# A change to a kernel

A Trainium2 kernel in raw Bass. Each change is traced through the code before it is run; then its result is given, and at the end why.

## The inputs

From the reference program:

~~~python
kernel_name = 'mk_dlrm_tower_d1_rec_r8_ad3c55'
~~~

The reference program's inputs, by name, type and shape:

~~~text
dense_ctx: float32 [2048, 16]
ids: int32 [2048, 39]
tbl_0: float32 [125000, 16]
tbl_1: float32 [1250, 16]
tbl_2: float32 [1250, 16]
tbl_3: float32 [1000, 16]
tbl_4: float32 [12500, 16]
tbl_5: float32 [1250, 16]
tbl_6: float32 [1000, 16]
tbl_7: float32 [125000, 16]
tbl_8: float32 [12500, 16]
tbl_9: float32 [1250, 16]
tbl_10: float32 [12500, 16]
tbl_11: float32 [125000, 16]
tbl_12: float32 [125000, 16]
tbl_13: float32 [12500, 16]
tbl_14: float32 [12500, 16]
tbl_15: float32 [1000, 16]
tbl_16: float32 [125000, 16]
tbl_17: float32 [125000, 16]
tbl_18: float32 [12500, 16]
tbl_19: float32 [125000, 16]
tbl_20: float32 [12500, 16]
tbl_21: float32 [1000, 16]
tbl_22: float32 [125000, 16]
tbl_23: float32 [12500, 16]
tbl_24: float32 [1000, 16]
tbl_25: float32 [1250, 16]
tbl_26: float32 [12500, 16]
tbl_27: float32 [1250, 16]
tbl_28: float32 [125000, 16]
tbl_29: float32 [12500, 16]
tbl_30: float32 [1000, 16]
tbl_31: float32 [12500, 16]
tbl_32: float32 [1250, 16]
tbl_33: float32 [1250, 16]
tbl_34: float32 [1000, 16]
tbl_35: float32 [12500, 16]
tbl_36: float32 [125000, 16]
tbl_37: float32 [1000, 16]
tbl_38: float32 [1000, 16]
W_top1: float32 [272, 512]
b_top1: float32 [512]
W_top2: float32 [512, 256]
b_top2: float32 [256]
W_top3: float32 [256, 1]
L0_rec_w0: float32 [39, 39, 128]
L0_rec_w1: float32 [39, 64, 128]
L0_rec_w2: float32 [39, 64, 128]
L0_rec_b0: float32 [128]
L0_rec_b1: float32 [128]
L0_rec_b2: float32 [128]
~~~

## The kernel

This version passes the check below.

~~~python
from contextlib import ExitStack
import concourse.bass as bass
from concourse import mybir
FP32 = mybir.dt.float32
FP32R = mybir.dt.float32r
I32 = mybir.dt.int32
ALU = mybir.AluOpType
ACT = mybir.ActivationFunctionType
B, F0, D = 2048, 39, 16
S = 128
HALF = S // 2
U1, U2, DENSE = 512, 256, 16
BT = B // 128
DQ = 4
SLOTS = BT * D // DQ
C = DQ * 128
HG, KG = 5, 4
NB0 = 7
STEPS = 20
PER_IT = 4 * STEPS
RING = 4
LAG = 3
CHUNKS = [(0, 0, 2, 2), (0, 2, 2, 2), (0, 4, 2, 2), (0, 6, 1, 1)]
for _layer in (1, 2):
    for _kg in range(KG):
        CHUNKS += [(_layer, _kg * HG, 3, 2), (_layer, _kg * HG + 3, 2, 1)]
LAST = {0: 3, 1: 11, 2: 19}
FIRST = {0: 0, 1: 4, 2: 12}
SPLIT_HG = (0, 1, 3)
FULL_HG = (2, 4)
MAX_SPLIT = 2
SUM_STEP = {0: LAST[0] + LAG + 1, 1: LAST[1] + LAG + 1, 2: LAST[2] + LAG + 1 - STEPS}
GATHERS = F0 // 3
SIDE_FIRST = 4
N_X = 1 + HG + 1
def pool_split(q, j):
    layer, _, _, ns = CHUNKS[j % STEPS]
    if layer == 0:
        return 1 if ns == 2 else 0
    if q == 3:
        return 1
    return 1 if ns == 1 or j % 4 == 0 else 0
def has_chunk(t):
    g, layer = t // STEPS, CHUNKS[t % STEPS][0]
    return t >= 0 and layer <= g < SLOTS + layer
def chunks(t):
    return sum(has_chunk(s) for s in range(t + 1))
def pool_subs(t):
    return sum(has_chunk(s) and pool_split(s // STEPS % 4, s % STEPS) > 0 for s in range(t + 1))
def dve_subs(t):
    return sum(has_chunk(s) and CHUNKS[s % STEPS][3] > pool_split(s // STEPS % 4, s % STEPS)
               for s in range(t + 1))
def column_of(t, layer):
    g, j = t // STEPS, t % STEPS
    if t < 0 or j != SUM_STEP[layer]:
        return None
    c = g - layer - (1 if layer == 2 else 0)
    return c if 0 <= c < SLOTS else None
def sums(t):
    return sum(column_of(s, layer) is not None for s in range(t + 1) for layer in range(3))
def later_sums(t):
    return sum((column_of(s, layer) or 0) % 4 > 0 for s in range(t + 1) for layer in range(3))
def lows(t):
    return sum(column_of(s, layer) is not None for s in range(t + 1) for layer in range(2))
def side_use(t):
    g, j = t // STEPS, t % STEPS
    if t < 0:
        return None
    if g + 1 < SLOTS and SIDE_FIRST <= j < SIDE_FIRST + N_X:
        return ("x", j - SIDE_FIRST)
    if g % 4 == 2 and 1 <= g // 4 <= BT and j in (13, 15, 17):
        return ("top", (j - 13) // 2)
    return None
def sides(t):
    return N_X + sum(side_use(s) is not None for s in range(t + 1))
TOP_DONE = 2 * STEPS + 17
N_LOADS = 5 + 4 + 6
_known = {}
def count(events, it, j):
    def at(n):
        key = (events, n, j)
        if key not in _known:
            _known[key] = events(PER_IT * n + j)
        return _known[key]
    if isinstance(it, int):
        return at(it)
    assert at(1) > 0
    each = at(2) - at(1)
    assert all(at(n) == at(1) + (n - 1) * each for n in range(2, BT - 1))
    return it * each + (at(1) - each)
def wait(engine, sem, value):
    if not isinstance(value, int) or value > 0:
        engine.wait_ge(sem, value)
def build(nc, ids, tables, dense_t, w0a, w0b, w1, w2, biases, wt1, wt1d, wt2, wt3, bt1, bt2,
          sel_in, ident_in, out):
    ctx = ExitStack()
    with ctx:
        def sb(name, shape, dt=FP32):
            return ctx.enter_context(nc.sbuf_tensor(name, shape, dt))
        def sem(name):
            return ctx.enter_context(nc.semaphore(name))
        ids_sb = sb("ids_sb", [128, F0], I32)
        emb = sb("emb", [128, F0 * D])
        emb_hl = sb("emb_hl", [128, 2, F0, D], FP32R)
        x_t = sb("x_t", [128, 2, C], FP32R)
        x_rep = sb("x_rep", [128, 4, HG, C])
        x_rep0 = sb("x_rep0", [128, 2, C])
        prod = sb("prod", [128, RING, 3, C])
        prod_h = sb("prod_h", [128, RING, MAX_SPLIT, C], FP32R)
        prod_l = sb("prod_l", [128, RING, MAX_SPLIT, C], FP32R)
        NS = len(SPLIT_HG)
        w0h = sb("w0h", [128, NB0, S], FP32R)
        w0l = sb("w0l", [128, NB0, S], FP32R)
        wh = {n: sb(f"w{n}h", [128, KG, NS, S], FP32R) for n in (1, 2)}
        wl = {n: sb(f"w{n}l", [128, KG, NS, S], FP32R) for n in (1, 2)}
        wf = {n: sb(f"w{n}f", [128, KG, HG - NS, S]) for n in (1, 2)}
        sel = sb("sel", [128, HG + 1 + NB0 + KG, 128], FP32R)
        SEL_X, SEL_ROT, SEL_K = 0, HG + 1, HG + 1 + NB0
        ident = sb("ident", [128, 128])
        bias = sb("bias", [128, 3])
        r = {n: sb(f"r{n}", [128, C]) for n in range(3)}
        xk = {n: sb(f"xk{n}", [128, 2, C], FP32R) for n in range(2)}
        half_sum = sb("half_sum", [128, 2, 128])
        dim_sum = sb("dim_sum", [128, 128])
        acc = {n: sb(f"acc{n}", [128, 128]) for n in range(3)}
        logits = {n: sb(f"logits{n}", [128, 128]) for n in range(3)}
        wt1_sb = sb("wt1_sb", [128, 3, U1])
        wt1d_sb = sb("wt1d_sb", [DENSE, U1])
        wt2_sb = sb("wt2_sb", [128, U1 // 128, U2])
        wt3_sb = sb("wt3_sb", [128, U2 // 128])
        bt1_sb = sb("bt1_sb", [128, U1 // 128])
        bt2_sb = sb("bt2_sb", [128, U2 // 128])
        dense_sb = sb("dense_sb", [DENSE, 128])
        h1 = sb("h1", [128, U1 // 128, 128])
        h2 = sb("h2", [128, U2 // 128, 128])
        y_sb = sb("y_sb", [1, 128])
        z = [ctx.enter_context(nc.psum_tensor(f"z{n}", [128, C], FP32)) for n in range(3)]
        rep = ctx.enter_context(nc.psum_tensor("rep", [128, 4, C], FP32))
        side = ctx.enter_context(nc.psum_tensor("side", [128, C], FP32))
        stage1 = prod[:, 0:2].rearrange("p r t c -> p (r t c)")[:, 0:KG * HG * S]
        stage2 = prod[:, 2:4].rearrange("p r t c -> p (r t c)")[:, 0:KG * HG * S]
        stage = {1: stage1.rearrange("p (k h s) -> p k h s", k=KG, h=HG),
                 2: stage2.rearrange("p (k h s) -> p k h s", k=KG, h=HG)}
        stage0 = x_rep[:, 3].rearrange("p t c -> p (t c)")
        stage0a = stage0[:, 0:NB0 * S]
        stage0b = stage0[:, NB0 * S:2 * NB0 * S]
        stage_sel = x_rep[:, 2].rearrange("p t c -> p (t c)")[:, 0:(SEL_K + KG) * 128]
        consts_in = sem("consts_in")
        weights_in = sem("weights_in")
        sel_ready = sem("sel_ready")
        w0_sum = sem("w0_sum")
        wh_ready = sem("wh_ready")
        wl_ready = sem("wl_ready")
        ids_in = sem("ids_in")
        gathered = sem("gathered")
        emb_h = sem("emb_h")
        emb_l = sem("emb_l")
        dense_in = sem("dense_in")
        selected = sem("selected")
        multiplied = sem("multiplied")
        rounded = sem("rounded")
        low_dve = sem("low_dve")
        low_pool = sem("low_pool")
        contracted = sem("contracted")
        side_ready = sem("side_ready")
        side_read = sem("side_read")
        layer_read = sem("layer_read")
        xk_low = sem("xk_low")
        summed = sem("summed")
        halved = sem("halved")
        quartered = sem("quartered")
        y_free = sem("y_free")
        block = ctx.enter_context(nc.Block())
        def each_iteration(engine, body):
            body(0, range(PER_IT))
            with engine.Fori(1, BT - 1) as it:
                body(it, range(PER_IT))
            body(BT - 1, range(PER_IT))
            body(BT, range(3 * STEPS))
        def absolute(it, j):
            return PER_IT * (it if isinstance(it, int) else 1) + j
        @block.sync
        def _(sp):
            sp.dma_start(ids_sb[:], ids[0:128, :]).then_inc(ids_in, 16)
            sp.dma_start(y_sb[:], dense_t[0:1, 0:128]).then_inc(y_free, 16)
            sp.dma_start(stage_sel, sel_in).then_inc(consts_in, 16)
            sp.dma_start(ident[:], ident_in).then_inc(consts_in, 16)
            loads = [(stage0a, w0a), (stage0b, w0b),
                     (stage1, w1.rearrange("p k h s -> p (k h s)")), (stage2, w2.rearrange("p k h s -> p (k h s)")),
                     (bias[:], biases)]
            for n, w in ((1, w1), (2, w2)):
                for i, hg in enumerate(FULL_HG):
                    loads.append((wf[n][:, :, i], w[:, :, hg]))
            loads += [(wt1_sb[:], wt1), (wt1d_sb[:], wt1d), (wt2_sb[:], wt2), (wt3_sb[:], wt3),
                      (bt1_sb[:], bt1), (bt2_sb[:], bt2)]
            for dst, src in loads:
                sp.dma_start(dst, src).then_inc(weights_in, 16)
            assert len(loads) == N_LOADS
            def next_ids(it):
                wait(sp, gathered, (it + 1) * (16 * F0))
                sp.dma_start(ids_sb[:], ids[bass.ds((it + 1) * 128, 128), :]).then_inc(ids_in, 16)
            def result(it):
                sp.wait_ge(side_read, count(sides, it, TOP_DONE - PER_IT))
                sp.dma_start(dense_sb[:], dense_t[:, bass.ds((it - 1) * 128, 128)]).then_inc(dense_in, 16)
                sp.wait_ge(side_read, count(sides, it, TOP_DONE))
                sp.dma_start(out[bass.ds(it - 1, 1), :], y_sb[:]).then_inc(y_free, 16)
            next_ids(0)
            with sp.Fori(1, BT - 1) as it:
                next_ids(it)
                result(it)
            result(BT - 1)
            result(BT)
            sp.wait_ge(y_free, 16 * (BT + 1))
        @block.gpsimd
        def _(pool):
            def lookup(f):
                nc.gpsimd.indirect_dma_start(
                    emb[:, f * D:(f + 1) * D], None, tables[f],
                    bass.IndirectOffsetOnAxis(ids_sb[:, f:f + 1], 0)).then_inc(gathered, 16)
            def low_part(it, j):
                t = absolute(it, j)
                q = t // STEPS % 4
                if not (has_chunk(t) and pool_split(q, j % STEPS)):
                    return
                n = CHUNKS[j % STEPS][3] - 1
                pool.wait_ge(rounded, count(chunks, it, j))
                nc.gpsimd.tensor_tensor(prod_l[:, j % RING, n], prod[:, j % RING, n],
                                        prod_h[:, j % RING, n].bitcast(FP32), ALU.subtract).then_inc(low_pool, 1)
            def add_up(it, j, layer):
                t = absolute(it, j)
                c = column_of(t, layer)
                if c is None:
                    return
                turn = count(sums, it, j)
                pool.wait_ge(layer_read, turn)
                wait(pool, summed, turn - 1)
                nc.gpsimd.tensor_tensor(half_sum[:].rearrange("p a b -> p (a b)"), r[layer][:, 0:256],
                                        r[layer][:, 256:512], ALU.add).then_inc(halved, 1)
                pool.wait_ge(halved, turn)
                if c % 4 == 0:
                    nc.gpsimd.tensor_tensor(acc[layer][:], half_sum[:, 0], half_sum[:, 1], ALU.add).then_inc(summed, 1)
                    return
                nc.gpsimd.tensor_tensor(dim_sum[:], half_sum[:, 0], half_sum[:, 1], ALU.add).then_inc(quartered, 1)
                pool.wait_ge(quartered, count(later_sums, it, j))
                if c % 4 < 3:
                    ins = nc.gpsimd.tensor_tensor(acc[layer][:], acc[layer][:], dim_sum[:], ALU.add)
                else:
                    wait(pool, side_read, count(sides, it, TOP_DONE - (0 if layer == 0 else PER_IT)))
                    ins = nc.gpsimd.tensor_tensor(logits[layer][:], acc[layer][:], dim_sum[:], ALU.add)
                ins.then_inc(summed, 1)
            def body(it, steps):
                for j in steps:
                    q, k = j // STEPS, j % STEPS
                    look_up = q < 3 and k < GATHERS and (not isinstance(it, int) or it < BT - 1)
                    if j == 0 and look_up:
                        pool.wait_ge(ids_in, (it + 2) * 16)
                        pool.wait_ge(emb_l, it + 1)
                    low_part(it, j)
                    if look_up:
                        lookup(q * GATHERS + k)
                    for layer in range(3):
                        add_up(it, j, layer)
            pool.wait_ge(ids_in, 16)
            for f in range(F0):
                lookup(f)
            each_iteration(pool, body)
        @block.scalar
        def _(act):
            def split_lookups(n):
                act.wait_ge(gathered, n * (16 * F0))
                nc.scalar.activation(emb_hl[:, 0].rearrange("p f d -> p (f d)"), emb[:], ACT.Copy).then_inc(emb_h, 1)
            def x_side(g, n, sides_done):
                act.wait_ge(side_ready, sides_done)
                if n == 0:
                    ins = nc.scalar.activation(x_t[0:2 * F0, g % 2], side[0:2 * F0, :], ACT.Copy)
                elif n <= HG:
                    ins = nc.scalar.activation(x_rep[:, g % 4, n - 1], side[:], ACT.Copy)
                else:
                    ins = nc.scalar.activation(x_rep0[:, g % 2], side[:], ACT.Copy)
                ins.then_inc(side_read, 1)
            def top_side(it, n, sides_done):
                act.wait_ge(side_ready, sides_done)
                if n == 0:
                    for m in range(U1 // 128):
                        ins = nc.scalar.activation(h1[:, m], side[:, m * 128:(m + 1) * 128], ACT.Relu,
                                                   bias=bt1_sb[:, m:m + 1])
                elif n == 1:
                    for m in range(U2 // 128):
                        ins = nc.scalar.activation(h2[:, m], side[:, m * 128:(m + 1) * 128], ACT.Relu,
                                                   bias=bt2_sb[:, m:m + 1])
                else:
                    act.wait_ge(y_free, it * 16)
                    ins = nc.scalar.activation(y_sb[:], side[0:1, 0:128], ACT.Copy)
                ins.then_inc(side_read, 1)
            def read_layer(it, j, layer):
                t = absolute(it, j)
                c = column_of(t, layer)
                if c is None:
                    return
                act.wait_ge(contracted, count(chunks, it, j - LAG - 1))
                wait(act, summed, count(sums, it, j - STEPS))
                if layer < 2:
                    wait(act, xk_low, count(lows, it, j - STEPS))
                ins = nc.scalar.activation(r[layer][:], z[layer][:], ACT.Relu, bias=bias[:, layer:layer + 1])
                if layer < 2:
                    p = slice(HALF, S) if layer == 0 else slice(0, HALF)
                    ins = nc.scalar.activation(xk[layer][p, c % 2], z[layer][p, :], ACT.Relu,
                                               bias=bias[p, layer:layer + 1])
                ins.then_inc(layer_read, 1)
            def body(it, steps):
                for j in steps:
                    t = absolute(it, j)
                    g = t // STEPS
                    if j == 3 * STEPS + 1 and (not isinstance(it, int) or it < BT - 1):
                        split_lookups(it + 2)
                    for layer in range(3):
                        read_layer(it, j, layer)
                    use = side_use(t)
                    if use and use[0] == "x":
                        x_side(g + 1, use[1], count(sides, it, j))
                    elif use:
                        top_side(it, use[1], count(sides, it, j))
                    if has_chunk(t):
                        ns = CHUNKS[j % STEPS][3]
                        act.wait_ge(multiplied, count(chunks, it, j))
                        nc.scalar.activation(prod_h[:, j % RING, 0:ns], prod[:, j % RING, 0:ns],
                                             ACT.Copy).then_inc(rounded, 1)
            act.wait_ge(w0_sum, 1)
            nc.scalar.activation(w0h[:].rearrange("p t s -> p (t s)"), stage0a, ACT.Copy).then_inc(wh_ready, 1)
            act.wait_ge(weights_in, 16 * N_LOADS)
            for n in (1, 2):
                for i, hg in enumerate(SPLIT_HG):
                    ins = nc.scalar.activation(wh[n][:, :, i], stage[n][:, :, hg], ACT.Copy)
                ins.then_inc(wh_ready, 1)
            split_lookups(1)
            for n in range(N_X):
                x_side(0, n, n + 1)
            each_iteration(act, body)
        @block.vector
        def _(dve):
            def split_lookups(n):
                dve.wait_ge(emb_h, n)
                nc.vector.tensor_tensor(emb_hl[:, 1].rearrange("p f d -> p (f d)"), emb[:],
                                        emb_hl[:, 0].rearrange("p f d -> p (f d)").bitcast(FP32),
                                        ALU.subtract).then_inc(emb_l, 1)
            def multiply(it, j):
                t = absolute(it, j)
                if not has_chunk(t):
                    return
                g, (layer, first, n, _) = t // STEPS, CHUNKS[j % STEPS]
                dst = prod[:, j % RING, 0:n]
                if layer == 0 and first == 0:
                    dve.wait_ge(side_read, count(sides, it, j - j % STEPS - 1))
                if layer == 0:
                    bank = first % 4
                    a = x_rep0[:, g % 2].unsqueeze(1).to_broadcast([128, n, C])
                    b = rep[:, bank:bank + n]
                else:
                    kg, hg = first // HG, first % HG
                    a = x_rep[:, (g - layer) % 4, hg:hg + n]
                    b = rep[:, kg].unsqueeze(1).to_broadcast([128, n, C])
                wait(dve, contracted, count(chunks, it, j - RING))
                dve.wait_ge(selected, count(chunks, it, j))
                nc.vector.tensor_tensor(dst, a, b, ALU.mult).then_inc(multiplied, 1)
            def low_part(it, j):
                t = absolute(it, j)
                if not has_chunk(t):
                    return
                ns = CHUNKS[j % STEPS][3]
                n = ns - pool_split(t // STEPS % 4, j % STEPS)
                if n == 0:
                    return
                dve.wait_ge(rounded, count(chunks, it, j))
                nc.vector.tensor_tensor(prod_l[:, j % RING, 0:n], prod[:, j % RING, 0:n],
                                        prod_h[:, j % RING, 0:n].bitcast(FP32), ALU.subtract).then_inc(low_dve, 1)
            def xk_low_part(it, j, layer):
                t = absolute(it, j)
                c = column_of(t, layer)
                if c is None:
                    return
                hi, lo = (slice(HALF, S), slice(0, HALF)) if layer == 0 else (slice(0, HALF), slice(HALF, S))
                dve.wait_ge(layer_read, count(sums, it, j))
                nc.vector.tensor_tensor(xk[layer][lo, c % 2], r[layer][hi], xk[layer][hi, c % 2].bitcast(FP32),
                                        ALU.subtract).then_inc(xk_low, 1)
            def body(it, steps):
                for j in steps:
                    multiply(it, j)
                    low_part(it, j - 1)
                    for layer in range(2):
                        xk_low_part(it, j, layer)
                    if j == 3 * STEPS + 2 and (not isinstance(it, int) or it < BT - 1):
                        split_lookups(it + 2)
            dve.wait_ge(consts_in, 32)
            nc.vector.tensor_copy(sel[:].rearrange("p t s -> p (t s)"), stage_sel).then_inc(sel_ready, 1)
            dve.wait_ge(weights_in, 16 * N_LOADS)
            nc.vector.tensor_tensor(stage0a, stage0a, stage0b, ALU.add).then_inc(w0_sum, 1)
            dve.wait_ge(w0_sum, 1)
            dve.wait_ge(wh_ready, 1)
            nc.vector.tensor_tensor(w0l[:].rearrange("p t s -> p (t s)"), stage0a,
                                    w0h[:].rearrange("p t s -> p (t s)").bitcast(FP32),
                                    ALU.subtract).then_inc(wl_ready, 1)
            for n in (1, 2):
                dve.wait_ge(wh_ready, n + 1)
                for i, hg in enumerate(SPLIT_HG):
                    ins = nc.vector.tensor_tensor(wl[n][:, :, i], stage[n][:, :, hg], wh[n][:, :, i].bitcast(FP32),
                                                  ALU.subtract)
                ins.then_inc(wl_ready, 1)
            split_lookups(1)
            dve.wait_ge(wl_ready, 3)
            each_iteration(dve, body)
        @block.tensor
        def _(pe):
            def x_side(g, n, sides_done):
                pe.wait_ge(side_read, sides_done - 1)
                if n == 0:
                    for i in range(DQ):
                        d = g % 4 * DQ + i
                        ins = nc.tensor.transpose(side[0:2 * F0, i * 128:(i + 1) * 128],
                                                  emb_hl[:, :, :, d].rearrange("p a f -> p (a f)").bitcast(FP32),
                                                  ident[:])
                else:
                    ins = nc.tensor.matmul(side[:], sel[0:2 * F0, SEL_X + n - 1], x_t[0:2 * F0, g % 2],
                                           start=True, stop=True)
                ins.then_inc(side_ready, 1)
            def top_side(it, n, sides_done):
                pe.wait_ge(side_read, sides_done - 1)
                if n == 0:
                    pe.wait_ge(dense_in, it * 16)
                    pe.wait_ge(summed, count(sums, it, 2 * STEPS + 12))
                    for m in range(U1 // 128):
                        o, cols = side[:, m * 128:(m + 1) * 128], slice(m * 128, (m + 1) * 128)
                        for n in range(3):
                            nc.tensor.matmul(o, wt1_sb[:, n, cols], logits[n][:], start=(n == 0), stop=False)
                        ins = nc.tensor.matmul(o, wt1d_sb[:, cols], dense_sb[:], start=False, stop=True)
                elif n == 1:
                    for m in range(U2 // 128):
                        for k in range(U1 // 128):
                            ins = nc.tensor.matmul(side[:, m * 128:(m + 1) * 128],
                                                   wt2_sb[:, k, m * 128:(m + 1) * 128], h1[:, k],
                                                   start=(k == 0), stop=(k == U1 // 128 - 1))
                else:
                    for k in range(U2 // 128):
                        ins = nc.tensor.matmul(side[0:1, 0:128], wt3_sb[:, k:k + 1], h2[:, k],
                                               start=(k == 0), stop=(k == U2 // 128 - 1))
                ins.then_inc(side_ready, 1)
            def select(it, j):
                t = absolute(it, j)
                if not has_chunk(t):
                    return
                g, (layer, first, n, _) = t // STEPS, CHUNKS[j % STEPS]
                if layer == 0:
                    if first == 0:
                        pe.wait_ge(side_read, count(sides, it, j - 1))
                    wait(pe, multiplied, count(chunks, it, j - 2))
                    for i in range(n):
                        ins = nc.tensor.matmul(rep[:, (first + i) % 4], sel[0:2 * F0, SEL_ROT + first + i],
                                               x_t[0:2 * F0, g % 2], start=True, stop=True)
                    ins.then_inc(selected, 1)
                elif first % HG == 0:
                    kg = first // HG
                    if kg == 0:
                        pe.wait_ge(xk_low, count(lows, it, j - j % STEPS - 1))
                    wait(pe, multiplied, count(chunks, it, j - 2))
                    nc.tensor.matmul(rep[:, kg], sel[:, SEL_K + kg], xk[layer - 1][:, (g - layer) % 2],
                                     start=True, stop=True).then_inc(selected, 2)
            def contract(it, j):
                t = absolute(it, j)
                if not has_chunk(t):
                    return
                layer, first, n, ns = CHUNKS[j % STEPS]
                k, place = j % STEPS, j % RING
                begin, end = k == FIRST[layer], k == LAST[layer]
                acc_z = z[layer][:]
                if begin:
                    wait(pe, layer_read, count(sums, it, j - k + SUM_STEP[layer] - (0 if layer == 2 else STEPS)))
                pe.wait_ge(multiplied, count(chunks, it, j))
                kg, hg = first // HG, first % HG
                for i in range(ns, n):
                    nc.tensor.matmul(acc_z, wf[layer][:, kg, FULL_HG.index(hg + i)], prod[:, place, i],
                                     start=begin and i == ns, stop=False)
                begin = begin and n == ns
                pe.wait_ge(rounded, count(chunks, it, j))
                if layer == 0:
                    w_high = [w0h[:, first + i] for i in range(ns)]
                    w_low = [w0l[:, first + i] for i in range(ns)]
                else:
                    w_high = [wh[layer][:, kg, SPLIT_HG.index(hg + i)] for i in range(ns)]
                    w_low = [wl[layer][:, kg, SPLIT_HG.index(hg + i)] for i in range(ns)]
                for i in range(ns):
                    nc.tensor.matmul(acc_z, w_high[i], prod_h[:, place, i], start=begin and i == 0, stop=False)
                    nc.tensor.matmul(acc_z, w_low[i], prod_h[:, place, i], start=False, stop=False)
                np_ = pool_split(t // STEPS % 4, k)
                if ns > np_:
                    pe.wait_ge(low_dve, count(dve_subs, it, j))
                for i in range(ns):
                    if np_ and i == ns - 1:
                        pe.wait_ge(low_pool, count(pool_subs, it, j))
                    ins = nc.tensor.matmul(acc_z, w_high[i], prod_l[:, place, i], start=False,
                                           stop=end and i == ns - 1)
                ins.then_inc(contracted, 1)
            def body(it, steps):
                for j in steps:
                    t = absolute(it, j)
                    select(it, j)
                    use = side_use(t)
                    if use and use[0] == "x":
                        if j == 3 * STEPS + SIDE_FIRST:
                            pe.wait_ge(emb_l, it + 2)
                        x_side(t // STEPS + 1, use[1], count(sides, it, j))
                    elif use:
                        top_side(it, use[1], count(sides, it, j))
                    contract(it, j - LAG)
            pe.wait_ge(consts_in, 32)
            pe.wait_ge(sel_ready, 1)
            pe.wait_ge(emb_l, 1)
            for n in range(N_X):
                if n == 0:
                    for i in range(DQ):
                        ins = nc.tensor.transpose(side[0:2 * F0, i * 128:(i + 1) * 128],
                                                  emb_hl[:, :, :, i].rearrange("p a f -> p (a f)").bitcast(FP32),
                                                  ident[:])
                    ins.then_inc(side_ready, 1)
                else:
                    x_side(0, n, n + 1)
            pe.wait_ge(weights_in, 16 * N_LOADS)
            pe.wait_ge(wl_ready, 3)
            each_iteration(pe, body)
def kernel(**inputs):
    import numpy as np
    import concourse.bacc as bacc
    from concourse.bass_utils import run_bass_kernel_spmd
    def a(name):
        return np.asarray(inputs[name])
    order0 = np.concatenate([np.arange(HALF, S), np.arange(0, HALF)])
    w0 = a("L0_rec_w0")[:, :, order0]
    w0a = np.zeros((128, NB0, S), w0.dtype)
    w0b = np.zeros((128, NB0, S), w0.dtype)
    n_sel = HG + 1 + NB0 + KG
    sel = np.zeros((128, n_sel, 128), np.float32)
    for tile in range(NB0):
        for jj in range(3):
            delta = 3 * tile + jj
            for h in range(F0):
                k, p = (h + delta) % F0, jj * F0 + h
                if delta <= F0 // 2:
                    w0a[p, tile] = w0[h, k]
                    if delta:
                        w0b[p, tile] = w0[k, h]
                sel[[k, F0 + k], HG + 1 + tile, p] = 1
                sel[[h, F0 + h], HG, p] = 1
    w12 = []
    for name in ("L0_rec_w1", "L0_rec_w2"):
        w = a(name)
        padded = np.zeros((HG * 8, HALF, S), w.dtype)
        padded[:F0] = w
        w12.append(padded.reshape(HG, 8, KG, 16, S).transpose(3, 1, 2, 0, 4).reshape(128, KG, HG, S))
    for p in range(128):
        for hg in range(HG):
            h = 8 * hg + p % 8
            if h < F0:
                sel[[h, F0 + h], hg, p] = 1
        for kg in range(KG):
            k = 16 * kg + p // 8
            sel[[k, HALF + k], HG + 1 + NB0 + kg, p] = 1
    wt1 = a("W_top1")
    wt1_layers = np.zeros((128, 3, U1), wt1.dtype)
    wt1_layers[:HALF, 0] = wt1[:HALF]
    wt1_layers[HALF:, 1] = wt1[HALF:S]
    wt1_layers[:, 2] = wt1[S:2 * S]
    arrays = {
        "ids": a("ids"),
        "dense_t": a("dense_ctx").T,
        "w0a": w0a.reshape(128, -1), "w0b": w0b.reshape(128, -1), "w1": w12[0], "w2": w12[1],
        "biases": np.stack([a("L0_rec_b0")[order0], a("L0_rec_b1"), a("L0_rec_b2")], axis=1),
        "wt1": wt1_layers,
        "wt1d": wt1[2 * S:],
        "wt2": a("W_top2").reshape(U1 // 128, 128, U2).transpose(1, 0, 2),
        "wt3": a("W_top3")[:, 0].reshape(U2 // 128, 128).T,
        "bt1": a("b_top1").reshape(U1 // 128, 128).T,
        "bt2": a("b_top2").reshape(U2 // 128, 128).T,
        "sel": sel.reshape(128, -1),
        "ident": np.eye(128, dtype=np.float32),
    }
    arrays.update({f"tbl_{f}": a(f"tbl_{f}") for f in range(F0)})
    arrays = {k: np.ascontiguousarray(v) for k, v in arrays.items()}
    nc = bacc.Bacc("TRN2", target_bir_lowering=False, num_devices=1)
    t = {k: nc.dram_tensor(f"in_{k}", v.shape, mybir.dt.from_np(v.dtype), kind="ExternalInput").ap()
         for k, v in arrays.items()}
    out = nc.dram_tensor("out", (BT, 128), FP32, kind="ExternalOutput").ap()
    build(nc, t["ids"], [t[f"tbl_{f}"] for f in range(F0)], t["dense_t"], t["w0a"], t["w0b"], t["w1"], t["w2"],
          t["biases"], t["wt1"], t["wt1d"], t["wt2"], t["wt3"], t["bt1"], t["bt2"], t["sel"], t["ident"], out)
    r = run_bass_kernel_spmd(nc, [{f"in_{k}": v for k, v in arrays.items()}], core_ids=[0])
    return r.results[0]["out"].reshape(B, 1)
~~~

## The check

Each version is built for the chip and then run in the instruction-level simulator with its race detector on. The run must end, and the outputs must be finite and agree with the reference within bounds. A version can fail by a data race, a semaphore race, a deadlock, NaN or inf, wrong values, a read of memory that it has not written, or a refusal by the build. The simulator fills memory that was never written with NaN and refuses most reads of bytes that still belong to an earlier tile.

## Change 1, to the kernel above

~~~diff
--- before.py
+++ after.py
@@ -31,8 +31,10 @@
 MAX_SPLIT = 2
 SUM_STEP = {0: LAST[0] + LAG + 1, 1: LAST[1] + LAG + 1, 2: LAST[2] + LAG + 1 - STEPS}
 GATHERS = F0 // 3
-SIDE_FIRST = 4
-N_X = 1 + HG + 1
+X_STEP = 3
+ROWS0 = 3 * F0
+X_ROWS = F0 + 3 * NB0
+X_LOADS = HG + 1 + NB0
 def pool_split(q, j):
     layer, _, _, ns = CHUNKS[j % STEPS]
     if layer == 0:
@@ -45,6 +47,8 @@
     return t >= 0 and layer <= g < SLOTS + layer
 def chunks(t):
     return sum(has_chunk(s) for s in range(t + 1))
+def selections(t):
+    return sum(has_chunk(s) and CHUNKS[s % STEPS][0] > 0 and CHUNKS[s % STEPS][1] % HG == 0 for s in range(t + 1))
 def pool_subs(t):
     return sum(has_chunk(s) and pool_split(s // STEPS % 4, s % STEPS) > 0 for s in range(t + 1))
 def dve_subs(t):
@@ -66,13 +70,13 @@
     g, j = t // STEPS, t % STEPS
     if t < 0:
         return None
-    if g + 1 < SLOTS and SIDE_FIRST <= j < SIDE_FIRST + N_X:
-        return ("x", j - SIDE_FIRST)
+    if g + 1 < SLOTS and j == X_STEP:
+        return "x"
     if g % 4 == 2 and 1 <= g // 4 <= BT and j in (13, 15, 17):
-        return ("top", (j - 13) // 2)
+        return (j - 13) // 2
     return None
 def sides(t):
-    return N_X + sum(side_use(s) is not None for s in range(t + 1))
+    return 1 + sum(side_use(s) is not None for s in range(t + 1))
 TOP_DONE = 2 * STEPS + 17
 N_LOADS = 5 + 4 + 6
 _known = {}
@@ -101,10 +105,11 @@
             return ctx.enter_context(nc.semaphore(name))
         ids_sb = sb("ids_sb", [128, F0], I32)
         emb = sb("emb", [128, F0 * D])
-        emb_hl = sb("emb_hl", [128, 2, F0, D], FP32R)
-        x_t = sb("x_t", [128, 2, C], FP32R)
+        emb_now = sb("emb_now", [128, F0, D])
+        x_t = sb("x_t", [2 * F0, C])
         x_rep = sb("x_rep", [128, 4, HG, C])
-        x_rep0 = sb("x_rep0", [128, 2, C])
+        x_rep0 = sb("x_rep0", [128, C])
+        x_rot = sb("x_rot", [128, NB0, C])
         prod = sb("prod", [128, RING, 3, C])
         prod_h = sb("prod_h", [128, RING, MAX_SPLIT, C], FP32R)
         prod_l = sb("prod_l", [128, RING, MAX_SPLIT, C], FP32R)
@@ -114,8 +119,7 @@
         wh = {n: sb(f"w{n}h", [128, KG, NS, S], FP32R) for n in (1, 2)}
         wl = {n: sb(f"w{n}l", [128, KG, NS, S], FP32R) for n in (1, 2)}
         wf = {n: sb(f"w{n}f", [128, KG, HG - NS, S]) for n in (1, 2)}
-        sel = sb("sel", [128, HG + 1 + NB0 + KG, 128], FP32R)
-        SEL_X, SEL_ROT, SEL_K = 0, HG + 1, HG + 1 + NB0
+        sel = sb("sel", [128, KG, 128], FP32R)
         ident = sb("ident", [128, 128])
         bias = sb("bias", [128, 3])
         r = {n: sb(f"r{n}", [128, C]) for n in range(3)}
@@ -144,7 +148,8 @@
         stage0 = x_rep[:, 3].rearrange("p t c -> p (t c)")
         stage0a = stage0[:, 0:NB0 * S]
         stage0b = stage0[:, NB0 * S:2 * NB0 * S]
-        stage_sel = x_rep[:, 2].rearrange("p t c -> p (t c)")[:, 0:(SEL_K + KG) * 128]
+        stage_sel = x_rep[:, 2, 0]
+        scratch = nc.dram_tensor("scratch", (X_ROWS, C), FP32, kind="Internal").ap()
         consts_in = sem("consts_in")
         weights_in = sem("weights_in")
         sel_ready = sem("sel_ready")
@@ -153,8 +158,10 @@
         wl_ready = sem("wl_ready")
         ids_in = sem("ids_in")
         gathered = sem("gathered")
-        emb_h = sem("emb_h")
-        emb_l = sem("emb_l")
+        emb_moved = sem("emb_moved")
+        x_out = sem("x_out")
+        x_in = sem("x_in")
+        pads = sem("pads")
         dense_in = sem("dense_in")
         selected = sem("selected")
         multiplied = sem("multiplied")
@@ -181,6 +188,26 @@
             return PER_IT * (it if isinstance(it, int) else 1) + j
         @block.sync
         def _(sp):
+            def values(*counts):
+                return [c if isinstance(c, int) else sp.snap(c) for c in counts]
+            def replicate(it, q, g):
+                n = it * 4 + (q + 1)
+                transposed, loaded, products, written = values(
+                    count(sides, it, q * STEPS + X_STEP), n * (16 * X_LOADS),
+                    count(chunks, it, q * STEPS + LAST[0]), n * 16 + 16)
+                sp.wait_ge(side_read, transposed)
+                wait(sp, x_in, loaded)
+                sp.dma_start(scratch, x_t[0:X_ROWS]).then_inc(x_out, 16)
+                wait(sp, multiplied, products)
+                sp.wait_ge(x_out, written)
+                for t in range(NB0):
+                    rows = scratch[3 * t:3 * t + F0]
+                    window = bass.AP(tensor=rows.tensor, offset=rows.offset, ap=[[C, F0], [C, 3], [1, C]])
+                    sp.dma_start(x_rot[0:ROWS0, t], window).then_inc(x_in, 16)
+                sp.dma_start(x_rep0[0:ROWS0], scratch[0:F0].unsqueeze(1).to_broadcast([F0, 3, C])).then_inc(x_in, 16)
+                for hg in range(HG):
+                    rows = scratch[8 * hg:8 * hg + 8].unsqueeze(0).to_broadcast([16, 8, C])
+                    sp.dma_start(x_rep[:, g, hg], rows).then_inc(x_in, 16)
             sp.dma_start(ids_sb[:], ids[0:128, :]).then_inc(ids_in, 16)
             sp.dma_start(y_sb[:], dense_t[0:1, 0:128]).then_inc(y_free, 16)
             sp.dma_start(stage_sel, sel_in).then_inc(consts_in, 16)
@@ -197,18 +224,32 @@
                 sp.dma_start(dst, src).then_inc(weights_in, 16)
             assert len(loads) == N_LOADS
             def next_ids(it):
-                wait(sp, gathered, (it + 1) * (16 * F0))
+                sp.wait_ge(gathered, (it + 1) * (16 * F0))
                 sp.dma_start(ids_sb[:], ids[bass.ds((it + 1) * 128, 128), :]).then_inc(ids_in, 16)
             def result(it):
                 sp.wait_ge(side_read, count(sides, it, TOP_DONE - PER_IT))
                 sp.dma_start(dense_sb[:], dense_t[:, bass.ds((it - 1) * 128, 128)]).then_inc(dense_in, 16)
                 sp.wait_ge(side_read, count(sides, it, TOP_DONE))
                 sp.dma_start(out[bass.ds(it - 1, 1), :], y_sb[:]).then_inc(y_free, 16)
+            sp.wait_ge(pads, 1)
+            sp.wait_ge(sel_ready, 1)
+            sp.wait_ge(wl_ready, 1)
+            replicate(0, -1, 0)
+            def body(it):
+                last = isinstance(it, int) and it == BT - 1
+                if not last:
+                    next_ids(it)
+                for q in range(3):
+                    replicate(it, q, q + 1)
+                result(it)
+                if not last:
+                    replicate(it, 3, 0)
             next_ids(0)
+            for q in range(4):
+                replicate(0, q, (q + 1) % 4)
             with sp.Fori(1, BT - 1) as it:
-                next_ids(it)
-                result(it)
-            result(BT - 1)
+                body(it)
+            body(BT - 1)
             result(BT)
             sp.wait_ge(y_free, 16 * (BT + 1))
         @block.gpsimd
@@ -254,7 +295,7 @@
                     look_up = q < 3 and k < GATHERS and (not isinstance(it, int) or it < BT - 1)
                     if j == 0 and look_up:
                         pool.wait_ge(ids_in, (it + 2) * 16)
-                        pool.wait_ge(emb_l, it + 1)
+                        pool.wait_ge(emb_moved, it + 1)
                     low_part(it, j)
                     if look_up:
                         lookup(q * GATHERS + k)
@@ -266,18 +307,13 @@
             each_iteration(pool, body)
         @block.scalar
         def _(act):
-            def split_lookups(n):
+            def move_lookups(n):
                 act.wait_ge(gathered, n * (16 * F0))
-                nc.scalar.activation(emb_hl[:, 0].rearrange("p f d -> p (f d)"), emb[:], ACT.Copy).then_inc(emb_h, 1)
-            def x_side(g, n, sides_done):
+                nc.scalar.activation(emb_now[:].rearrange("p f d -> p (f d)"), emb[:], ACT.Copy).then_inc(emb_moved, 1)
+            def x_side(it, n, sides_done):
+                wait(act, x_out, n * 16)
                 act.wait_ge(side_ready, sides_done)
-                if n == 0:
-                    ins = nc.scalar.activation(x_t[0:2 * F0, g % 2], side[0:2 * F0, :], ACT.Copy)
-                elif n <= HG:
-                    ins = nc.scalar.activation(x_rep[:, g % 4, n - 1], side[:], ACT.Copy)
-                else:
-                    ins = nc.scalar.activation(x_rep0[:, g % 2], side[:], ACT.Copy)
-                ins.then_inc(side_read, 1)
+                nc.scalar.activation(x_t[:], side[0:2 * F0, :], ACT.Copy).then_inc(side_read, 1)
             def top_side(it, n, sides_done):
                 act.wait_ge(side_ready, sides_done)
                 if n == 0:
@@ -312,14 +348,14 @@
                     t = absolute(it, j)
                     g = t // STEPS
                     if j == 3 * STEPS + 1 and (not isinstance(it, int) or it < BT - 1):
-                        split_lookups(it + 2)
+                        move_lookups(it + 2)
                     for layer in range(3):
                         read_layer(it, j, layer)
                     use = side_use(t)
-                    if use and use[0] == "x":
-                        x_side(g + 1, use[1], count(sides, it, j))
-                    elif use:
-                        top_side(it, use[1], count(sides, it, j))
+                    if use == "x":
+                        x_side(it, it * 4 + (g % 4 + 1), count(sides, it, j))
+                    elif use is not None:
+                        top_side(it, use, count(sides, it, j))
                     if has_chunk(t):
                         ns = CHUNKS[j % STEPS][3]
                         act.wait_ge(multiplied, count(chunks, it, j))
@@ -332,17 +368,11 @@
                 for i, hg in enumerate(SPLIT_HG):
                     ins = nc.scalar.activation(wh[n][:, :, i], stage[n][:, :, hg], ACT.Copy)
                 ins.then_inc(wh_ready, 1)
-            split_lookups(1)
-            for n in range(N_X):
-                x_side(0, n, n + 1)
+            move_lookups(1)
+            x_side(0, 0, 1)
             each_iteration(act, body)
         @block.vector
         def _(dve):
-            def split_lookups(n):
-                dve.wait_ge(emb_h, n)
-                nc.vector.tensor_tensor(emb_hl[:, 1].rearrange("p f d -> p (f d)"), emb[:],
-                                        emb_hl[:, 0].rearrange("p f d -> p (f d)").bitcast(FP32),
-                                        ALU.subtract).then_inc(emb_l, 1)
             def multiply(it, j):
                 t = absolute(it, j)
                 if not has_chunk(t):
@@ -350,17 +380,17 @@
                 g, (layer, first, n, _) = t // STEPS, CHUNKS[j % STEPS]
                 dst = prod[:, j % RING, 0:n]
                 if layer == 0 and first == 0:
-                    dve.wait_ge(side_read, count(sides, it, j - j % STEPS - 1))
+                    dve.wait_ge(x_in, (it * 4 + (g % 4 + 1)) * (16 * X_LOADS))
                 if layer == 0:
-                    bank = first % 4
-                    a = x_rep0[:, g % 2].unsqueeze(1).to_broadcast([128, n, C])
-                    b = rep[:, bank:bank + n]
+                    a = x_rep0[:].unsqueeze(1).to_broadcast([128, n, C])
+                    b = x_rot[:, first:first + n]
                 else:
                     kg, hg = first // HG, first % HG
                     a = x_rep[:, (g - layer) % 4, hg:hg + n]
                     b = rep[:, kg].unsqueeze(1).to_broadcast([128, n, C])
                 wait(dve, contracted, count(chunks, it, j - RING))
-                dve.wait_ge(selected, count(chunks, it, j))
+                if layer:
+                    dve.wait_ge(selected, count(selections, it, j))
                 nc.vector.tensor_tensor(dst, a, b, ALU.mult).then_inc(multiplied, 1)
             def low_part(it, j):
                 t = absolute(it, j)
@@ -388,8 +418,9 @@
                     low_part(it, j - 1)
                     for layer in range(2):
                         xk_low_part(it, j, layer)
-                    if j == 3 * STEPS + 2 and (not isinstance(it, int) or it < BT - 1):
-                        split_lookups(it + 2)
+            for t in (x_rep0[96:128], x_rot[96:128].rearrange("p t c -> p (t c)")):
+                ins = nc.vector.memset(t, 0.0)
+            ins.then_inc(pads, 1)
             dve.wait_ge(consts_in, 32)
             nc.vector.tensor_copy(sel[:].rearrange("p t s -> p (t s)"), stage_sel).then_inc(sel_ready, 1)
             dve.wait_ge(weights_in, 16 * N_LOADS)
@@ -405,22 +436,15 @@
                     ins = nc.vector.tensor_tensor(wl[n][:, :, i], stage[n][:, :, hg], wh[n][:, :, i].bitcast(FP32),
                                                   ALU.subtract)
                 ins.then_inc(wl_ready, 1)
-            split_lookups(1)
             dve.wait_ge(wl_ready, 3)
             each_iteration(dve, body)
         @block.tensor
         def _(pe):
-            def x_side(g, n, sides_done):
-                pe.wait_ge(side_read, sides_done - 1)
-                if n == 0:
-                    for i in range(DQ):
-                        d = g % 4 * DQ + i
-                        ins = nc.tensor.transpose(side[0:2 * F0, i * 128:(i + 1) * 128],
-                                                  emb_hl[:, :, :, d].rearrange("p a f -> p (a f)").bitcast(FP32),
-                                                  ident[:])
-                else:
-                    ins = nc.tensor.matmul(side[:], sel[0:2 * F0, SEL_X + n - 1], x_t[0:2 * F0, g % 2],
-                                           start=True, stop=True)
+            def x_side(g, sides_done):
+                wait(pe, side_read, sides_done - 1)
+                for i in range(DQ):
+                    x = emb_now[:, :, g % 4 * DQ + i].unsqueeze(1).to_broadcast([128, 2, F0])
+                    ins = nc.tensor.transpose(side[0:2 * F0, i * 128:(i + 1) * 128], x, ident[:])
                 ins.then_inc(side_ready, 1)
             def top_side(it, n, sides_done):
                 pe.wait_ge(side_read, sides_done - 1)
@@ -448,21 +472,13 @@
                 if not has_chunk(t):
                     return
                 g, (layer, first, n, _) = t // STEPS, CHUNKS[j % STEPS]
-                if layer == 0:
-                    if first == 0:
-                        pe.wait_ge(side_read, count(sides, it, j - 1))
-                    wait(pe, multiplied, count(chunks, it, j - 2))
-                    for i in range(n):
-                        ins = nc.tensor.matmul(rep[:, (first + i) % 4], sel[0:2 * F0, SEL_ROT + first + i],
-                                               x_t[0:2 * F0, g % 2], start=True, stop=True)
-                    ins.then_inc(selected, 1)
-                elif first % HG == 0:
+                if layer and first % HG == 0:
                     kg = first // HG
                     if kg == 0:
                         pe.wait_ge(xk_low, count(lows, it, j - j % STEPS - 1))
                     wait(pe, multiplied, count(chunks, it, j - 2))
-                    nc.tensor.matmul(rep[:, kg], sel[:, SEL_K + kg], xk[layer - 1][:, (g - layer) % 2],
-                                     start=True, stop=True).then_inc(selected, 2)
+                    nc.tensor.matmul(rep[:, kg], sel[:, kg], xk[layer - 1][:, (g - layer) % 2],
+                                     start=True, stop=True).then_inc(selected, 1)
             def contract(it, j):
                 t = absolute(it, j)
                 if not has_chunk(t):
@@ -503,25 +519,17 @@
                     t = absolute(it, j)
                     select(it, j)
                     use = side_use(t)
-                    if use and use[0] == "x":
-                        if j == 3 * STEPS + SIDE_FIRST:
-                            pe.wait_ge(emb_l, it + 2)
-                        x_side(t // STEPS + 1, use[1], count(sides, it, j))
-                    elif use:
-                        top_side(it, use[1], count(sides, it, j))
+                    if use == "x":
+                        if j == 3 * STEPS + X_STEP:
+                            pe.wait_ge(emb_moved, it + 2)
+                        x_side(t // STEPS + 1, count(sides, it, j))
+                    elif use is not None:
+                        top_side(it, use, count(sides, it, j))
                     contract(it, j - LAG)
             pe.wait_ge(consts_in, 32)
             pe.wait_ge(sel_ready, 1)
-            pe.wait_ge(emb_l, 1)
-            for n in range(N_X):
-                if n == 0:
-                    for i in range(DQ):
-                        ins = nc.tensor.transpose(side[0:2 * F0, i * 128:(i + 1) * 128],
-                                                  emb_hl[:, :, :, i].rearrange("p a f -> p (a f)").bitcast(FP32),
-                                                  ident[:])
-                    ins.then_inc(side_ready, 1)
-                else:
-                    x_side(0, n, n + 1)
+            pe.wait_ge(emb_moved, 1)
+            x_side(0, 1)
             pe.wait_ge(weights_in, 16 * N_LOADS)
             pe.wait_ge(wl_ready, 3)
             each_iteration(pe, body)
@@ -535,19 +543,16 @@
     w0 = a("L0_rec_w0")[:, :, order0]
     w0a = np.zeros((128, NB0, S), w0.dtype)
     w0b = np.zeros((128, NB0, S), w0.dtype)
-    n_sel = HG + 1 + NB0 + KG
-    sel = np.zeros((128, n_sel, 128), np.float32)
+    sel = np.zeros((128, KG, 128), np.float32)
     for tile in range(NB0):
         for jj in range(3):
             delta = 3 * tile + jj
             for h in range(F0):
-                k, p = (h + delta) % F0, jj * F0 + h
+                k, p = (h + delta) % F0, 3 * h + jj
                 if delta <= F0 // 2:
                     w0a[p, tile] = w0[h, k]
                     if delta:
                         w0b[p, tile] = w0[k, h]
-                sel[[k, F0 + k], HG + 1 + tile, p] = 1
-                sel[[h, F0 + h], HG, p] = 1
     w12 = []
     for name in ("L0_rec_w1", "L0_rec_w2"):
         w = a(name)
@@ -555,13 +560,9 @@
         padded[:F0] = w
         w12.append(padded.reshape(HG, 8, KG, 16, S).transpose(3, 1, 2, 0, 4).reshape(128, KG, HG, S))
     for p in range(128):
-        for hg in range(HG):
-            h = 8 * hg + p % 8
-            if h < F0:
-                sel[[h, F0 + h], hg, p] = 1
         for kg in range(KG):
             k = 16 * kg + p // 8
-            sel[[k, HALF + k], HG + 1 + NB0 + kg, p] = 1
+            sel[[k, HALF + k], kg, p] = 1
     wt1 = a("W_top1")
     wt1_layers = np.zeros((128, 3, U1), wt1.dtype)
     wt1_layers[:HALF, 0] = wt1[:HALF]
~~~

### Trace

1. Hunks in order.
   - Constants: X_STEP=3, ROWS0=117, X_ROWS=39+21=60, X_LOADS=5+1+7=13. `selections` is new. `side_use` has one "x" per slot and tops 0/1/2. `sides` starts at 1.
   - Buffers: `emb_now`, one `x_t` [78,512], one `x_rep0`, new `x_rot`, `sel` cut to [128,4,128], DRAM `scratch` [60,512].
   - Semaphores: `emb_moved`, `x_out`, `x_in`, `pads`.
   - sync: `replicate` and a new order with next_ids and result.
   - Pool: waits on `emb_moved`.
   - Scalar: `move_lookups`, and one copy per slot.
   - Vector: waits on `x_in` and `selections`, memsets of the pads, no split.
   - Tensor: broadcast transposes, no layer-0 selection.
   - Host: w0 rows are p=3h+jj; the sel table holds K only.

2. Space. The changes are emb −2496, x_t −2048, x_rep0 −2048, x_rot +14336 and sel −6656 bytes, a net +1088. The sum over all SBUF tensors is about 199.8 thousand bytes. The Trainium skill's SBUF page gives roughly 208 KiB (212992) usable, so more than 13 KB remains.

3. Is the data layout right? The transpose input is x_f twice, so x_t row r holds x[r mod 39], r<78. `x_t[0:X_ROWS]` writes scratch rows 0..59. Window t reads row 3t+h+jj, at most 18+38+2=58. It lands on partition 3h+jj, holding x[(h+3t+jj) mod 39] as the host's `k` wants. `x_rep0` partition 3h+jj holds x_h. `x_rep` partition p holds row 8hg+p%8, at most 39. Row 39 is x_0, against zero-padded weights. The values agree.

4. Partitions 117..127 of x_rot and x_rep0: who writes them? The memsets of [96:128], zero, start on a legal quadrant. Their overlap with DMA rows 96..116 is ordered by `sp.wait_ge(pads, 1)`. Only the second memset increments, but VectorE is a strict FIFO, and the w0a/w0b rows there are zero. The first multiply is also reached through pads, the DMA and x_in. No NaN arises here.

5. Staging. `stage_sel = x_rep[:, 2, 0]` is 512 columns, which equals KG*128. It is read by the sel copy, then `sp.wait_ge(sel_ready, 1)`. stage0 lies in x_rep[:,3], is read by Scalar (wh_ready) and Vector (wl_ready), and is covered by `sp.wait_ge(wl_ready, 1)`. Replicas enter slot 2 or 3 only afterwards.

6. `replicate`, first trip (0,-1,0): n=0; sides(-17)=1; loaded 0 is skipped; products 0 is skipped; written=16. It issues 13 loads, so x_in becomes 208. Vector at step 0 waits (0+0+1)*208=208. This agrees.
   Trip (0,0,1): n=1, sides(3)=2, x_in≥208, x_out≥32, multiplied≥4.
   Middle trip, it=5 q=3: n=24, g=0, x_in≥4992, and Vector at it=6 q=0 waits 25*208=5200.
   Last trip, it=15 q=2: n=63, g=3, total 64*208=13312. Vector's slot 63 waits for exactly that. Slots 0..63 are each made once.

7. Can replicas overwrite live data? For x_rot and x_rep0 the last readers are layer-0 steps 0..3 of slot n-1, covered by `wait(sp, multiplied, products)`. x_rep[:, n%4] held column n-4, whose last reader is layer 2 in slot n-2; that is earlier than the same wait. Scratch reuse is covered by x_in≥n*208. Scratch write before read is covered by x_out≥16n+16. For x_t, Scalar's `wait(act, x_out, n*16)` covers the previous reading DMA.

8. Do several DMAs on x_in make an early pass possible? Thirteen run at once, and the DMA page warns about partial increments. Every wait is the total of all loads issued so far, and the next thirteen start only after sp has seen that total. x_out has one DMA in flight. No intermediate value is used.

9. Removed waits. emb_now: `move_lookups` at j=61 follows Scalar's x_side at j=43, which waited side_ready after the transposes of slot 4it+3. PE at j=63 waits emb_moved≥it+2. Pool overwrites emb after emb_moved≥it+1. In the prologue PE has `pe.wait_ge(emb_moved, 1)`. The transposes read d=0..3 for slot 0, and later slots use g%4. All are ordered.

10. `selected` now rises by 1 per kg, and `selections` counts chunks of layers 1 and 2 with first%5==0. The second chunk of a kg has the same cumulative value. rep bank kg is rewritten eight steps after its previous use, with multiplied through j-2 awaited, so its readers at j-8 and j-7 are done. Layer 0 no longer touches rep. Neighbouring kg use other banks.

11. Deadlock? sp order in a middle iteration is ids, three replicas, result, fourth replica. Replica 3 waits step 43. Result's dense load then releases PE at step 53, and result waits step 57. Scalar at step 63 waits x_out for slot 4it+3, already written by replicate(it,2). The fourth replica waits side_read of step 63 and products of step 63. Those products need slot 4it+3's x_in, which was issued before result. next_ids(it+1) follows, and Pool may be late at j=0, but nothing sp awaited earlier needs it. In the prologue, side_read≥1 needs emb_moved and sel_ready, and all weight loads are issued before sp blocks. The final result(16) uses tops in slot 66. No cycle appears.

12. `count` in loops: sides grows 7 per iteration from it=1 and chunks 80, and q=3 at n=14 still has slot 59. The linearity assertion holds.

13. Operand legality. The transpose input is now [128,2,39] with a zero step, partition in dim 0, dims on the free side: a legal pattern, though its builder checks are not printed. DMA destinations are [117,512] or [128,512] and sources [39,3,512] or [16,8,512], equal element counts. The SBUF side steps partitions only in dim 0, and a source may repeat. Whether the builder demands equal shapes is not shown; the Trainium skill does not say. Sixteen `snap` values in sp's loop body are also unproven but not shown to be over a limit.

14. Weighing. No race, cycle or layout fault was found. The riskiest new access is the replica overwrite of x_rot, x_rep0 and x_rep, closed by `wait(sp, multiplied, products)` together with the x_in wait. What remains is a builder refusal of a reshaped DMA or a 3-D transpose operand. The forecast is a pass.

Verdict before the run: it passes the check (chance of passing: 80 in 100).

### Result

The version was refused by the build.

~~~text
AssertionError: matmul: the stationary operand (lhsT) lowers to [[624, 128], [0, 2], [16, 39]], which must be a [K, M] pattern with exactly one free dimension (got 3 dims including the partition dim); slice or rearrange lhsT so its free dims merge (the compiler back end: "RHS AP can only have one free dimension")
  line 591, in kernel: build(nc, t["ids"], [t[f"tbl_{f}"] for f in range(F0)], t["dense_t"], t["w0a"], t["w0b"], t["w1"], t["w2"],
  line 441, in build: @block.tensor
  line 532, in _: x_side(0, 1)
  line 447, in x_side: ins = nc.tensor.transpose(side[0:2 * F0, i * 128:(i + 1) * 128], x, ident[:])
~~~

## Trying a fix

The build stops at the first `x_side(0, 1)` on TensorE. The change's line `x = emb_now[:, :, g % 4 * DQ + i].unsqueeze(1).to_broadcast([128, 2, F0])` makes the stationary operand `[[624, 128], [0, 2], [16, 39]]`: 624 = 39 * 16 elements per partition, two copies at step 0, and 39 fields at step 16. Merging the copies would need an outer step of 39 * 16 = 624, not 0, so two free dims remain where one is allowed. The old `emb_hl` held two real halves that merged. A repair can supply 78 fields at one step. Storing two copies in `emb_now` does so and leaves `x_t`, `scratch` and all counts alone; transposing 39 fields would need further scratch writes. This is the only printed transpose operand with a broadcast.

~~~diff
--- before.py
+++ after.py
@@ -106,5 +106,5 @@
         ids_sb = sb("ids_sb", [128, F0], I32)
         emb = sb("emb", [128, F0 * D])
-        emb_now = sb("emb_now", [128, F0, D])
+        emb_now = sb("emb_now", [128, 2, F0, D])
         x_t = sb("x_t", [2 * F0, C])
         x_rep = sb("x_rep", [128, 4, HG, C])
@@ -310,5 +310,7 @@
             def move_lookups(n):
                 act.wait_ge(gathered, n * (16 * F0))
-                nc.scalar.activation(emb_now[:].rearrange("p f d -> p (f d)"), emb[:], ACT.Copy).then_inc(emb_moved, 1)
+                for a in range(2):
+                    ins = nc.scalar.activation(emb_now[:, a].rearrange("p f d -> p (f d)"), emb[:], ACT.Copy)
+                ins.then_inc(emb_moved, 1)
             def x_side(it, n, sides_done):
                 wait(act, x_out, n * 16)
@@ -444,5 +446,5 @@
                 wait(pe, side_read, sides_done - 1)
                 for i in range(DQ):
-                    x = emb_now[:, :, g % 4 * DQ + i].unsqueeze(1).to_broadcast([128, 2, F0])
+                    x = emb_now[:, :, :, g % 4 * DQ + i].rearrange("p a f -> p (a f)")
                     ins = nc.tensor.transpose(side[0:2 * F0, i * 128:(i + 1) * 128], x, ident[:])
                 ins.then_inc(side_ready, 1)
~~~

The two copies lie 624 elements apart, so the operand merges to 78 columns at step 16, as `emb_hl` did. `emb_moved` still rises once, after the second copy. The extra 2496 bytes bring the trace's sum to about 202.3 thousand, under the roughly 208 KiB. The call stack shows the sync block, with its reshaped DMAs and `snap` calls, already traced. The risk left is a hidden race or wrong value in the replica DMAs, which the trace's counts speak against. Chance of passing: 83 in 100.

The patched version passed the check.

The run confirms the cause: with two stored copies in `emb_now` the build accepts the transposes and the whole check passes, though the patched version was not run on a chip. The patch cures the fault and keeps the change's replication through DRAM. It gives up the single stored copy: 2496 more bytes and a second ScalarE copy in each `move_lookups`. No other printed place needs mending.

## Why change 1 failed

The rule that decides the case comes from the message: the stationary operand of a TensorE matmul, which here is the input of a transpose, must be a [K, M] pattern with exactly one free dimension. Before the change these lines were protected by storage: the high and low parts were real bytes in `emb_hl`, and `rearrange("p a f -> p (a f)")` turned them into one free dimension.

On a chip. The build refuses this version, so no program exists and nothing reaches a chip.

The trace in hindsight. Step 13 visited the line and closed it wrongly: "The transpose input is now [128,2,39] with a zero step, partition in dim 0, dims on the free side: a legal pattern". It checked only that partitions come from dim 0, and assumed that any number of free dims would do for a TensorE stationary operand. Step 14 then named "a 3-D transpose operand" as a remaining risk and still forecast a pass.

The diff pointed at the difference. The removed line flattened its view, and the new line has no flattening. Step 9 looked at the transposes for the order and the columns of their reads, not for the shape of the operand.

Step 10's "eight steps after its previous use" holds only from layer 1 to layer 2. From layer 2 to the next slot's layer 1 the distance is twelve steps, and its conclusion still stands. The refused build never reached the simulator, so it tested none of the race and deadlock steps; the patched version, which differs in three small edits, passed the check.

To carry over. When the view that feeds a TensorE stationary operand changes, the input of a transpose included, write out the operand's step and count pairs and check that the free dims merge into one. A dim of step 0 and a count above 1 does not merge with a dim inside it that has a count above 1 and a step other than 0.
